# A change to a kernel

A Trainium2 kernel in raw Bass. Each change is traced through the code before it is run; then its result is given, and at the end why.

## The inputs

The reference program's inputs, by name, type and shape:

~~~text
x: float32 [16, 256, 256]
ctx_1024: float32 [16, 256, 256]
g_xattn: float32 [1]
g_ffn: float32 [1]
L0_xattn_w_q: float32 [256, 256]
L0_xattn_b_q: float32 [256]
L0_xattn_w_k: float32 [256, 256]
L0_xattn_b_k: float32 [256]
L0_xattn_w_v: float32 [256, 256]
L0_xattn_b_v: float32 [256]
L0_xattn_w_o: float32 [256, 256]
L0_xattn_b_o: float32 [256]
L0_ffn_conf_w: float32 [8, 256]
L0_ffn_conf_b: float32 [8]
L0_ffn_gate_w: float32 [8, 1024, 256]
L0_ffn_up_w: float32 [8, 1024, 256]
L0_ffn_down_w: float32 [8, 256, 1024]
L0_ffn_wealth: float32 [8]
~~~

## The kernel

This version passes the check below. Parts that the changes do not touch are left out, as marked.

~~~python
import concourse.bass as bass
from concourse import mybir
from contextlib import ExitStack
BATCHES, SEQ, D = 16, 256, 256
HEADS, DK = 16, 16
EXPERTS, INNER = 8, 1024
P = 128
TOKENS = BATCHES * SEQ
HC = D // P
QT = SEQ // P
SLOT = 32
GROUPS = HEADS * SLOT // P
# ... lines 13 to 23 left out
COMB = D
TOKCOL = D + EXPERTS
# ... lines 26 to 30 left out
WCOLS = 3 * HC * INNER
# ... lines 32 to 39 left out
def build_program(nc, x, ctxT, wq, wk, wv, wo, bq, bk, bv, bo, confT, conf_b, wealth, g_attn, g_ffn,
                  gate_T, up_T, down_T, ident, tri, expert_row, expert_no, token_no, ones_at, pick_rows, pad_rows, out):
    disp = nc.dram_tensor("dispatched", [EXPERTS * REGION, ROW], fp32, kind="Internal").ap()
    with ExitStack() as keep:
        def sb(stack, name, shape, dt=fp32):
            return stack.enter_context(nc.sbuf_tensor(name, shape, dt))
# ... lines 46 to 60 left out
        *attention, attention_over = attention_stage(nc, sb, sem, load_third, stage, disp, out, x, ctxT, wq, wk, wv, wo,
# ... lines 62 to 66 left out
        def _(sp):
            attention[0](sp)
            experts[0](sp)
# ... lines 70 to 85 left out
class Alone:
    def __init__(self, eng, name, seen):
        self.eng, self.seen, self.register = eng, seen, eng.alloc_register(name)
    def wait_ge(self, semaphore, value):
        if not isinstance(value, int):
            self.eng.reg_mov(self.register, value)
            value = self.register
        self.eng.wait_ge(*self.seen)
        self.eng.wait_ge(semaphore, value)
def attention_stage(nc, sb_in, sem, load_third, stage, disp, out, x, ctxT, wq, wk, wv, wo,
                    bq, bk, bv, bo, confT, conf_b, wealth, g_attn, g_ffn, ident, tri,
                    expert_row, expert_no, token_no, ones_at, pick_rows, pad_rows, idn, pads, s_padded, counts, tiles):
    with ExitStack() as own:
        def sb(name, shape, dt=fp32):
            return sb_in(own, name, shape, dt)
        x_all = sb("x_all", [P, BATCHES, QT, D])
        cT = [sb(f"ctxT{i}", [P, HC, SEQ]) for i in range(2)]
        wq_s = sb("wq_s", [P, HC, D])
# ... lines 104 to 109 stand in the diff
        bo_s = sb("bo_s", [P, D])
        conf_s = sb("conf_s", [P, HC, EXPERTS])
        cb_s = sb("cb_s", [P, QT, EXPERTS])
        wealth_s = sb("wealth_s", [P, QT, EXPERTS])
        eoff = sb("eoff", [P, QT, EXPERTS])
        eno = sb("eno", [P, QT, EXPERTS])
        tok = sb("tok", [P, BATCHES * QT], i32)
        tri_s = sb("tri_s", [P, P])
        before = sb("before", [P, P], f32r)
        ones = sb("ones", [P, P], f32r)
        gates = sb("gates", [P, 2])
        tg = sb("tg", [P, 2])
        minus_half = sb("minus_half", [P, QT])
        stats = sb("stats", [P, QT, 6])
# ... lines 124 to 130 left out
        xn = sb("xn", [P, QT, D])
        xT = sb("xT", [P, HC, SEQ])
        dense = {what: sb(f"{what}_dense", [P, HC, SEQ]) for what in "QK"}
        high = {what: sb(f"{what}_high", [P, HC, SEQ], f32r) for what in "QK"}
        rest = {what: sb(f"{what}_rest", [P, HC, SEQ], f32r) for what in "QK"}
        q = [sb(f"queries{i}", [P, HPAIRS, SEQ], f32r) for i in range(2)]
        k = [sb(f"keys{i}", [P, HPAIRS, SEQ], f32r) for i in range(2)]
        picks = {what: sb(f"picks_{what}", [P, QT, P], f32r) for what in ("Q high", "Q rest", "K high", "K rest")}
        ones_row = sb("ones_row", [P, 1])
        max_neg = sb("max_neg", [P, QT, HEADS])
        max_rows = sb("max_rows", [HEADS, SEQ], f32r)
        v = [sb(f"values{i}", [P, QT, HEADS, SLOT]) for i in range(2)]
        probs = [sb(f"probs{i}", [P, HPG, QT, SEQ]) for i in range(2)]
        oS = sb("oS", [P, GROUPS, SEQ])
        rsum = sb("rsum", [P, QT, HEADS])
        on = sb("on", [P, QT, D])
        oT = sb("oT", [P, HC, SEQ])
        row = [sb(f"row{i}", [P, QT, ROW]) for i in range(2)]
        x2T = sb("x2T", [P, HC, SEQ])
# ... lines 150 to 154 left out
        bqs = sb("bqs", [P, HC])
# ... lines 156 to 163 left out
        ed = sb("ed", [P, QT])
        w1 = sb("w1", [P, QT])
        s8 = sb("s8", [P, QT, EXPERTS])
        sum2 = sb("sum2", [P, QT])
        c8 = sb("c8", [P, QT, EXPERTS])
        w2 = sb("w2", [P, QT])
        posf = sb("posf", [P, 2, QT])
        posi = sb("posi", [P, 2, QT], i32)
        scores = own.enter_context(nc.psum_tensor("scores", [P, HPP * QT, SEQ], fp32))
        maxps = own.enter_context(nc.psum_tensor("maxps", [P, 2, QT, SEQ], fp32))
        pv = own.enter_context(nc.psum_tensor("pv", [P, 512], fp32))
        misc = own.enter_context(nc.psum_tensor("misc", [P, MISC, 2, 256], fp32))
        names = """x_loaded x_rest_loaded ctx_loaded consts_loaded pads_loaded pads_stored consts_made constants_ready
            misc_written ln_stats ln_chain ln_scaled ln_done ln2_chain ln2_stats ln2_scaled
# ... lines 178 to 184 stand in the diff
        BACK = ["TO0", "TO1", "TN", "WO", "TX2", "LG"]
        FULL = ["V", "TO0", "TO1", "K", "TX", "TN", "WO", "RK", "Q", "TX2", "MT", "LG"]
        class Use:
            def __init__(self, order, before, rounds=None):
                self.order, self.before = order, before
                self.phase, self.rounds = (before % MISC, before // MISC) if rounds is None else (0, rounds)
            def place(self, what):
                n = self.phase + self.order.index(what)
                return n % MISC, self.rounds + n // MISC
            def bank(self, what):
                return misc[:, self.place(what)[0]]
            def freed(self, what):
                return misc_read[self.place(what)[0]]
            def free(self, eng, what):
                n, uses = self.place(what)
                if not (isinstance(uses, int) and uses == 0):
                    eng.wait_ge(misc_read[n], uses)
            def written(self, eng, what):
                eng.wait_ge(s["misc_written"], self.before + (self.order.index(what) + 1))
# ... lines 204 to 208 left out
        def units_before(b):
            last = isinstance(b, int) and b == BATCHES - 1
            return b * len(UNITS) + (2 * len(STACKS) if not last else len(STACKS))
        def unit(b, what):
            order = [n for n in UNITS if n not in STACKS] if isinstance(b, int) and b >= BATCHES - 2 else UNITS
            return units_before(b) + order.index(what)
        def has_two_homes(b):
            return isinstance(b, int) and b == BATCHES - 1
# ... lines 217 to 224 left out
        PRO0 = Use(["TX", "K", "Q"], 0)
        PRO1 = Use(["V", "TX", "K", "Q", "MT"], after_all(PRO0))
# ... lines 227 to 235 left out
        ITER14 = Use(without(AHEAD), after_all(full_use(BATCHES - 3)))
# ... lines 237 to 239 left out
        def over_batches(eng, body):
            body(0, 0, ITER0, True, True, False, False)
            body(1, 1, ITER1, True, True, True, False)
            with eng.Fori(1, BATCHES // 2 - 1) as i:
                for b, par in ((i * 2, 0), (i * 2 + 1, 1)):
                    body(b, par, full_use(b), True, True, True, True)
            body(BATCHES - 2, 0, ITER14, False, True, True, True)
            body(BATCHES - 1, 1, ITER15, False, False, True, True)
        def of_batch(b, t):
            return x_all[:, bass.ds(b, 1), t, :].rearrange("p o d -> p (o d)")
        def is_first(b):
            return isinstance(b, int) and b == 0
# ... lines 252 to 260 left out
        def attention_over(eng):
            eng.wait_ge(s["counted"], 1)
            eng.wait_ge(s["second_ready"], BATCHES + 1)
            eng.wait_ge(s["scattered"], BATCHES * 16 * 2 * QT)
            eng.wait_ge(s["x2_stored"], 16 * BATCHES)
# ... lines 266 to 272 left out
        def sync_attention(sp):
            def load_x(b, loaded="x_loaded"):
                sp.dma_start(x_all[:, b], x[b].rearrange("(t p) d -> p t d", p=P)).then_inc(s[loaded], 16)
            def load(of_all, name):
                for to, of in of_all:
                    sp.dma_start(to, of).then_inc(s[name], 16)
            def load_ctx(b, par):
                if not is_first(b):
                    sp.wait_ge(s["ctx_loaded"], b * 16)
                sp.dma_start(cT[par][:], ctxT[bass.ds(b, 1)].rearrange("o (c p) s -> p (o c) s", p=P)).then_inc(s["ctx_loaded"], 16)
            load_x(0)
            first = ((idn[:], ident), (wk_s[:], wk.rearrange("(c p) n -> p c n", p=P)), (bk_s[:], bk),
# ... lines 285 to 287 left out
            load_ctx(0, 0)
            load(first[1:], "first_loaded")
            load(((probs[0][:, :, 0, :], pick_rows),), "picks_loaded")
            load_ctx(1, 1)
            sp.wait_ge(s["x_loaded"], 16)
            load_x(1)
            consts = ((wv_s[:], wv.rearrange("(c p) n -> p c n", p=P)), (bv_s[:], bv),
# ... lines 295 to 299 left out
            assert len(consts) == NCONST
            load(consts, "consts_loaded")
            load(((pads[:], pad_rows),), "pads_loaded")
            def store_shift(b, par, use):
                use.read(sp, "MT")
                for u in range(HPP):
                    row_ = u * STACK + SHIFT
                    sp.dma_start(q[par][row_:row_ + 1].bitcast(fp32), max_rows[u * HPAIRS:(u + 1) * HPAIRS].bitcast(fp32)).then_inc(s["shifted"], 16)
            for b in range(2, BATCHES):
                load_x(b, "x_rest_loaded")
            store_shift(0, 0, PRO1)
            sp.wait_ge(s["pads_loaded"], 16)
            sp.dma_start(out[TOKENS:], pads[:, 0:D]).then_inc(s["pads_stored"], 16)
            def store_residual(b, use):
                use.read(sp, "WO")
# ... lines 315 to 323 stand in the diff
                    store_shift(b + 1, 1 - par, use)
            over_batches(sp, body)
            store_residual(BATCHES - 1, EPILOGUE)
            pad_experts(sp, range(0, EXPERTS, 2))
            sp.wait_ge(s["x2_stored"], 16 * BATCHES)
            sp.wait_ge(s["pads_stored"], 16)
        def tensor_attention(pe):
            mm = nc.tensor.matmul
            def turn(source, what, use):
                use.free(pe, what)
                for t in range(QT):
                    for c in range(HC):
                        last = nc.tensor.transpose(use.bank(what)[:, c, t * P:(t + 1) * P], source[:, t, c * P:(c + 1) * P], idn[:])
                last.then_inc(s["misc_written"], 1)
# ... lines 338 to 340 left out
            def project(weights, source, what, use):
                use.free(pe, what)
                for o in range(HC):
                    for c in range(HC):
                        last = mm(use.bank(what)[:, o, :], weights[:, c, o * P:(o + 1) * P], source[:, c, :], start=c == 0, stop=c == HC - 1)
                last.then_inc(s["misc_written"], 1)
            def project_q(use):
                use.read(pe, "TX")
                project(wq_s, xT, "Q", use)
            def project_k(b, par, use):
                pe.wait_ge(s["ctx_loaded"], b * 16 + 16)
                project(wk_s, cT[par], "K", use)
            def project_v(par, use):
                use.free(pe, "V")
# ... lines 355 to 360 stand in the diff
                    pe.wait_ge(s["unit_read"], n)
            def stack(b, what, c, n):
                if c == 0:
                    pe.wait_ge(s["q_split" if what == "Q" else "k_split"], b + 1)
                write_unit(n)
                for i in range(QT):
                    for part, source in (("high", high), ("rest", rest)):
                        for half in range(HPP):
                            r = slice(half * STACK, (half + 1) * STACK)
                            last = mm(scores[:, half * QT + i, :], picks[f"{what} {part}"][r, i, :], source[what][r, c, :],
                                      start=part == "high", stop=part == "rest")
                last.then_inc(s["unit_written"], 1)
            def max_scores(b, par, pair, units):
                if pair == 0:
                    pe.wait_ge(s["unit_read"], units)
                if not (is_first(b) and pair == 0):
                    pe.wait_ge(s["max_taken"], b * HPAIRS + pair)
                for t in range(QT):
                    for u in range(HPP):
                        r = slice(u * STACK, u * STACK + SHIFT)
                        last = mm(maxps[:, u, t, :], q[par][r, pair, t * P:(t + 1) * P], k[par][r, pair, :], start=True, stop=True)
                last.then_inc(s["max_scored"], 1)
            def turn_maxima(b, use):
                pe.wait_ge(s["max_taken"], b * HPAIRS + HPAIRS)
                use.free(pe, "MT")
                for t in range(QT):
                    last = nc.tensor.transpose(use.bank("MT")[0:HEADS, 0, t * P:(t + 1) * P], max_neg[:, t, :], idn[:])
                last.then_inc(s["misc_written"], 1)
            def score(b, par, pair):
                if pair == 0:
                    pe.wait_ge(s["shifted"], b * (16 * HPP) + 16 * HPP)
                if has_two_homes(b) and pair > 0:
                    if pair == 1:
                        pe.wait_ge(s["max_taken"], BATCHES * HPAIRS)
# ... lines 395 to 398 left out
                for t in range(QT):
                    for u in range(HPP):
                        r = slice(u * STACK, (u + 1) * STACK)
                        last = mm(to[:, u * QT + t, :], k[par][r, pair, t * P:(t + 1) * P], q[par][r, pair, :],
                                  start=True, stop=True)
                last.then_inc(s["unit_written"], 1)
            def weigh(b, par, g):
                pe.wait_ge(s["unit_read"], unit(b, f"S{2 * g + 1}") + 1)
                if not (is_first(b) and g == 0):
                    pe.wait_ge(s["pv_read"], b * GROUPS + g)
                for t in range(QT):
                    for j in range(HPG):
                        last = mm(pv[j * SLOT:(j + 1) * SLOT, 0:SEQ], v[par][:, t, g * HPG + j, :], probs[g % 2][:, j, t, :],
                                  start=t == 0, stop=t == QT - 1)
                last.then_inc(s["pv_done"], 1)
            def turn_heads(b, t, use):
                if t == 0:
                    pe.wait_ge(s["pv_read"], b * GROUPS + GROUPS)
                use.free(pe, f"TO{t}")
                for g in range(GROUPS):
                    last = nc.tensor.transpose(use.bank(f"TO{t}")[:, g // 2, (g % 2) * P:(g % 2 + 1) * P], oS[:, g, t * P:(t + 1) * P], idn[:])
                last.then_inc(s["misc_written"], 1)
# ... lines 421 to 423 left out
            def attn_out(use):
                use.read(pe, "TN")
                use.free(pe, "WO")
                for t in range(QT):
                    for c in range(HC):
                        last = mm(use.bank("WO")[:, t, :], oT[:, c, t * P:(t + 1) * P], wo_s[:, c, :], start=c == 0, stop=c == HC - 1)
                last.then_inc(s["misc_written"], 1)
# ... lines 431 to 433 left out
            def logits(use):
                use.read(pe, "TX2")
                use.free(pe, "LG")
                for t in range(QT):
                    for c in range(HC):
                        last = mm(use.bank("LG")[:, t, 0:EXPERTS], x2T[:, c, t * P:(t + 1) * P], conf_s[:, c, :], start=c == 0, stop=c == HC - 1)
                last.then_inc(s["misc_written"], 1)
            def ranks(b, use):
                pe.wait_ge(s["masks_ready"], b + 1)
                use.free(pe, "RK")
                for t in range(QT):
                    mm(use.bank("RK")[:, t, 0:EXPERTS], before[:], m12[:, t, :], start=True, stop=False)
                    if t == 1:
                        mm(use.bank("RK")[:, t, 0:EXPERTS], ones[:], m12[:, 0, :], start=False, stop=False)
                    last = mm(use.bank("RK")[:, t, 0:EXPERTS], ones[:], macc[:], start=False, stop=True)
                last.then_inc(s["misc_written"], 1)
# ... lines 450 to 461 left out
            turn_x(1, PRO1)
            max_scores(0, 0, 0, len(STACKS))
            project_k(1, 1, PRO1)
            max_scores(0, 0, 1, len(STACKS))
            project_q(PRO1)
            for pair in range(2, HPAIRS):
                max_scores(0, 0, pair, len(STACKS))
                if pair < 6:
                    stack_first(1, STACKS[pair - 2])
            turn_maxima(0, PRO1)
            def body(b, par, use, ahead, nxt, back, late):
                def max_of_next(pair):
                    if nxt:
                        max_scores(b + 1, 1 - par, pair, units_before(b))
# ... lines 476 to 483 stand in the diff
                score(b, par, 0)
# ... lines 485 to 492 stand in the diff
                    turn_x(b + 2, use)
                if back:
                    turn_normed(use)
                score(b, par, 2)
                weigh(b, par, 0)
                score(b, par, 3)
                max_of_next(3)
                if back:
                    attn_out(use)
                score(b, par, 4)
                max_of_next(4)
                if late:
                    ranks(b - 2, use)
                stack_ahead("K0")
                weigh(b, par, 1)
                score(b, par, 5)
                if ahead:
                    project_q(use)
                max_of_next(5)
                score(b, par, 6)
                weigh(b, par, 2)
                max_of_next(6)
                score(b, par, 7)
                if back:
                    turn_x2(b - 1, 1 - par, use)
                max_of_next(7)
                stack_ahead("K1")
                weigh(b, par, 3)
                if nxt:
                    turn_maxima(b + 1, use)
                stack_ahead("Q0")
# ... lines 524 to 529 stand in the diff
            turn_heads(last_batch, 1, EPILOGUE)
            turn_normed(EPILOGUE)
            attn_out(EPILOGUE)
            ranks(last_batch - 1, EPILOGUE)
            turn_x2(last_batch, last_batch % 2, EPILOGUE)
            logits(EPILOGUE)
            ranks(last_batch, EPILOGUE2)
            pe.wait_ge(s["rows_ready"], BATCHES)
            EPILOGUE2.free(pe, "COUNT")
            mm(EPILOGUE2.bank("COUNT")[:, 0, 0:EXPERTS], ones[:], macc[:], start=True, stop=True).then_inc(s["misc_written"], 1)
        def scalar_attention(act):
            def exps(b, pair):
                act.wait_ge(s["unit_written"], unit(b, f"S{pair}") + 1)
                g = pair // 2
                if not (is_first(b) and g < 2):
# ... lines 545 to 558 left out
            def norm_x2(b, par):
                act.wait_ge(s["ln2_scaled"], b + 1)
                if not (isinstance(b, int) and b < 2):
                    act.wait_ge(s["scattered"], (b - 1) * (16 * 2 * QT))
                for t in range(QT):
                    nc.scalar.activation(row[par][:, t, 0:D], of_batch(b, t), ACT.Identity, bias=shift2[:, t:t + 1],
                                         scale=rstd2[:, t:t + 1]).then_inc(s["ln2_done"], 1)
            def read_whole(to, what, use):
                use.written(act, what)
                nc.scalar.activation(to, use.bank(what)[:], ACT.Copy).then_inc(use.freed(what), 1)
            def read_dense(b, what, bias, scale, use):
                use.written(act, what)
                if not is_first(b):
                    act.wait_ge(s["q_split" if what == "Q" else "k_split"], b)
                for c in range(HC):
                    last = nc.scalar.activation(dense[what][:, c, :], use.bank(what)[:, c, :], ACT.Identity, bias=bias[:, c:c + 1], scale=scale)
# ... lines 575 to 577 left out
            def read_k(b, use):
                read_dense(b, "K", bk_s, 1.0, use)
            def read_pv(b, g):
                act.wait_ge(s["pv_done"], b * GROUPS + (g + 1))
                nc.scalar.activation(oS[:, g, :], pv[:, 0:SEQ], ACT.Copy).then_inc(s["pv_read"], 1)
# ... lines 583 to 588 left out
            def high_part(b, what, use):
                use.read(act, what)
                if not is_first(b):
                    act.wait_ge(s["unit_written"], first_stack_unit(b - 1, what + "1") + 1)
                nc.scalar.activation(high[what][:], dense[what][:], ACT.Copy).then_inc(s["high_chain"], 1)
# ... lines 594 to 596 left out
            for b, use in ((0, PRO0), (1, PRO1)):
# ... lines 598 to 600 left out
                high_part(b, "K", use)
# ... lines 602 to 608 left out
            def body(b, par, use, ahead, nxt, back, late):
                def stack_ahead(what):
                    if ahead:
                        read_stack(par, what[0], int(what[1]), unit(b, what))
                if ahead:
# ... lines 614 to 616 left out
                if ahead:
# ... lines 618 to 630 left out
                if ahead:
# ... lines 632 to 647 left out
            second_weight(BATCHES - 2)
            norm_x2(BATCHES - 1, (BATCHES - 1) % 2)
            read_whole(x2T[:], "TX2", EPILOGUE)
            sigmoid(EPILOGUE)
            second_weight(BATCHES - 1)
            nc.scalar.activation(ez[:], z[:], ACT.Silu).then_inc(s["second_ready"], 1)
            pad_experts(act, range(1, EXPERTS, 2))
        def vector_attention(dve):
            V = nc.vector
            alone = Alone(dve, "dve_awaited", (s["x_loaded"], 16))
# ... lines 658 to 660 left out
            def stats_x(b):
                if isinstance(b, int) and b < 2:
                    dve.wait_ge(s["x_loaded"], b * 16 + 16)
                else:
                    dve.wait_ge(s["x_rest_loaded"], 16 * (BATCHES - 2))
                if not is_first(b):
                    alone.wait_ge(s["ln_stats"], b)
                link = chain(alone, "ln_chain", QT, b)
                for t in range(QT):
                    link(V.bn_stats(stats[:, t, :], of_batch(b, t)))
                if not is_first(b):
                    alone.wait_ge(s["ln_done"], b * QT)
# ... lines 673 to 675 left out
            def norm_heads(b, t, use):
                use.written(dve, f"TO{t}")
                heads = use.bank(f"TO{t}")[:].rearrange("p a (h c) -> p (a h) c", c=SLOT)
                V.reciprocal(rsum[:, t, :], heads[:, :, DK]).then_inc(s["sums_inverted"], 1)
                dve.wait_ge(s["sums_inverted"], b * QT + (t + 1))
                V.tensor_tensor(on[:, t, :].rearrange("p (h d) -> p h d", d=DK), heads[:, :, 0:DK],
                                rsum[:, t, :].unsqueeze(2).to_broadcast([P, HEADS, DK]), ALU.mult).then_inc(use.freed(f"TO{t}"), 1)
            def residual(b, use):
                use.written(dve, "WO")
                dve.wait_ge(s["bias_added"], b + 1)
                if not is_first(b):
                    dve.wait_ge(s["ln2_done"], b * QT)
                xb = x_all[:, bass.ds(b, 1)].rearrange("p o t d -> p (o t d)")
                V.scalar_tensor_tensor(xb, use.bank("WO")[:].rearrange("p t d -> p (t d)"), tg[:, 0:1], xb,
                                       ALU.mult, ALU.add).then_inc(use.freed("WO"), 1)
                use.read(alone, "WO")
                link = chain(alone, "ln2_chain", QT, b)
                for t in range(QT):
                    link(V.bn_stats(stats2[:, t, :], of_batch(b, t)))
# ... lines 695 to 700 stand in the diff
                    last = V.tensor_tensor(v[par][:, t, :, 0:DK], use.bank("V")[:, t, :].rearrange("p (h d) -> p h d", d=DK),
                                           bv_s[:].rearrange("p (h d) -> p h d", d=DK), ALU.add)
                last.then_inc(use.freed("V"), 1)
            def maxima(b, pair):
                dve.wait_ge(s["max_scored"], b * HPAIRS + (pair + 1))
                to = max_neg[:].rearrange("p t (u n) -> p u t n", u=HPP)[:, :, :, pair]
                V.tensor_reduce(to, maxps[:], AX.X, ALU.max, negate=True).then_inc(s["max_taken"], 1)
            def read_maxima(b, use):
                use.written(dve, "MT")
                if not is_first(b):
                    dve.wait_ge(s["shifted"], b * (16 * HPP))
                V.tensor_copy(max_rows[:], use.bank("MT")[0:HEADS, 0, :]).then_inc(use.freed("MT"), 1)
            def read_logits(b, use):
                use.written(dve, "LG")
                V.tensor_tensor(z[:], use.bank("LG")[:, :, 0:EXPERTS], cb_s[:], ALU.add).then_inc(use.freed("LG"), 1)
# ... lines 716 to 726 left out
            def second_choice(b):
# ... lines 728 to 730 left out
                V.tensor_tensor(dv[:], v2[:], v1[:], ALU.subtract)
# ... lines 732 to 736 left out
            def positions(b, par, use):
                use.written(dve, "RK")
                if not is_first(b):
                    dve.wait_ge(s["scattered"], b * (16 * 2 * QT))
                V.tensor_tensor(u8[:], use.bank("RK")[:, :, 0:EXPERTS], eoff[:], ALU.add).then_inc(use.freed("RK"), 1)
# ... lines 742 to 761 left out
            def rest_part(b, what):
                dve.wait_ge(s["high_chain"], b * 2 + (1 if what == "K" else 2))
                V.tensor_tensor(rest[what][:], dense[what][:], high[what][:].bitcast(fp32),
                                ALU.subtract).then_inc(s["q_split" if what == "Q" else "k_split"], 1)
            stats_x(0)
            dve.wait_ge(s["picks_loaded"], 16)
            for n, what in enumerate("QK"):
                for m, part in enumerate(("high", "rest")):
# ... lines 770 to 773 left out
            V.memset(v[1][:], 1.0)
            V.memset(macc[:].bitcast(fp32), 0.0)
            rest_part(0, "K")
            for rows in row:
                V.memset(rows[:, :, D:], 0.0)
            rest_part(0, "Q")
            V.memset(ones[:].bitcast(fp32), 1.0).then_inc(s["constants_ready"], 1)
            dve.wait_ge(s["constants_ready"], 1)
            dve.wait_ge(s["consts_loaded"], 16 * NCONST)
            dve.wait_ge(s["consts_made"], 2)
            V.tensor_copy(before[:], tri_s[:])
            read_v(0, PRO1)
            for pair in range(HPAIRS):
                maxima(0, pair)
                if pair == 1:
# ... lines 789 to 794 stand in the diff
                    if nxt:
                        maxima(b + 1, pair)
                if ahead:
                    stats_x(b + 2)
                if nxt:
                    read_v(1 - par, use)
                max_of_next(0)
                if back:
                    norm_heads(b - 1, 0, use)
                max_of_next(1)
                if back:
                    norm_heads(b - 1, 1, use)
                max_of_next(2)
                if late:
                    first_choice(b - 2)
# ... lines 810 to 820 left out
                if nxt:
# ... lines 822 to 825 left out
            b = BATCHES - 1
# ... lines 827 to 836 left out
            EPILOGUE2.written(dve, "COUNT")
            link = chain(dve, "count_chain", 2, 0)
            link(V.tensor_copy(counts[:], EPILOGUE2.bank("COUNT")[:, 0, 0:EXPERTS]))
            link(V.tensor_scalar(tiles[:], EPILOGUE2.bank("COUNT")[:, 0, 0:EXPERTS], float(TILE - 1 - FIRST), None, ALU.add))
            V.tensor_single_scalar(tiles[:], tiles[:], TILE.bit_length() - 1, ALU.arith_shift_right).then_inc(s["counted"], 1)
            dve.wait_ge(s["counted"], 1)
        def gpsimd_attention(pool):
            G = nc.gpsimd
            alone = Alone(pool, "pool_awaited", (s["half_made"], 1))
            def scale_of(b, name, stats_ready, mv_, rstd_, shift_, done):
                alone.wait_ge(s[stats_ready], b + 1)
                link = chain(alone, name, 3, b)
                link(G.tensor_scalar(rstd_[:], mv_[:, :, 1], EPS, None, ALU.add))
                link(G.tensor_tensor(rstd_[:], rstd_[:], minus_half[:], ALU.pow))
                link(G.tensor_tensor(shift_[:], mv_[:, :, 0], rstd_[:], ALU.mult))
                G.tensor_scalar(shift_[:], shift_[:], -1.0, None, ALU.mult).then_inc(s[done], 1)
            def scale_x(b):
                scale_of(b, "scale_chain", "ln_stats", mv, rstd, shift, "ln_scaled")
            def add_bias(b):
# ... lines 856 to 861 stand in the diff
                    alone.wait_ge(s["unit_written"], units)
                G.tensor_copy(high[what][:], dense[what][:]).then_inc(s["high_chain"], 1)
                alone.wait_ge(s["high_chain"], b * 2 + (1 if what == "K" else 2))
                G.tensor_tensor(rest[what][:], dense[what][:], high[what][:].bitcast(fp32),
                                ALU.subtract).then_inc(s["q_split" if what == "Q" else "k_split"], 1)
            def scatter(b, par):
                alone.wait_ge(s["rows_ready"], b + 1)
                for t in range(QT):
                    for c in range(2):
                        pool.indirect_dma_start(disp, bass.IndirectOffsetOnAxis(posi[:, c, t:t + 1], axis=0),
                                                row[par][:, t, :], None).then_inc(s["scattered"], 16)
            G.memset(minus_half[:], -0.5).then_inc(s["half_made"], 1)
            pool.wait_ge(s["half_made"], 1)
            scale_x(0)
            scale_x(1)
            pool.wait_ge(s["first_loaded"], 16 * NFIRST)
            pool.wait_ge(s["ctx_loaded"], 32)
# ... lines 879 to 881 left out
            pool.wait_ge(s["consts_made"], 2)
            G.tensor_scalar(bo_s[:], bo_s[:], tg[:, 0:1], None, ALU.mult).then_inc(s["values_made"], 1)
            pool.wait_ge(s["values_made"], 1)
            add_bias(0)
            add_bias(1)
            def body(b, par, use, ahead, nxt, back, late):
                if ahead:
                    scale_x(b + 2)
                    split(b + 2, "K", use, units_before(b) + (UNITS.index("K1") + 1 - len(UNITS)))
                if back:
                    scale_of(b - 1, "scale2_chain", "ln2_stats", mv2, rstd2, shift2, "ln2_scaled")
                if ahead:
                    split(b + 2, "Q", use, units_before(b))
                if late:
# ... lines 896 to 901 stand in the diff
            scatter(BATCHES - 1, (BATCHES - 1) % 2)
        return sync_attention, tensor_attention, scalar_attention, vector_attention, gpsimd_attention, attention_over
def expert_stage(nc, sb_in, sem, load_third, disp, out, idn, tiles, stage, s_stage, s_hi, s_split, s_padded, attention_over):
    with ExitStack() as own:
        def sb(name, shape, dt=fp32):
            return sb_in(own, name, shape, dt)
        stages = [stage] + [sb(f"stage{i}", [P, WCOLS]) for i in range(1, STAGES)]
        split = sb("w_split", [P, 2, WCOLS], f32r)
        hi, lo = split[:, 0, :], split[:, 1, :]
        xg = sb("xg", [P, TT, ROW])
        x_hi = sb("x_hi", [P, HC, TILE], f32r)
        x_lo = sb("x_lo", [P, HC, TILE], f32r)
        x_full = sb("x_full", [P, HC, FIRST])
        silu = [sb(f"silu{i}", [P, 2, TILE]) for i in range(2)]
# ... lines 916 to 921 left out
        y = sb("y", [P, TT, D])
        y_rest = sb("y_rest", [P, TT, D])
# ... lines 924 to 926 left out
        turned = own.enter_context(nc.psum_tensor("turned", [P, HC, TILE], fp32))
# ... lines 928 to 954 left out
        def weights(of, mat):
            return of[:, mat * third:(mat + 1) * third].rearrange("p (c n) -> p c n", c=IC if mat == 2 else HC)
        def wait_stage(eng, e, n):
            eng.wait_ge(s_stage[e % STAGES][n], 16 * (e // STAGES + 1))
        def over_tiles(eng, name, first, rest, before_rest=None):
            r = eng.alloc_register(name)
            eng.reg_mov(r, 0)
            for e in range(EXPERTS):
# ... lines 963 to 965 left out
                with eng.If(count > 0):
                    if before_rest:
                        before_rest(e)
                    with eng.Fori(0, count) as j:
                        done = eng.snap(r)
                        rest(e, j, done, done + (e + 1))
                        eng.reg_add(r, r, 1)
            return eng.snap(r)
        def over_tiles_hinted(eng, name, first, rest, before_rest):
# ... lines 975 to 977 left out
            for e in range(EXPERTS):
# ... lines 979 to 985 left out
                with nc.body(body, valid_engines=[eng.engine]):
                    before_rest(e)
                    with eng.Fori(0, count) as j:
                        done = eng.snap(r)
                        rest(e, j, done, done + (e + 1))
# ... lines 991 to 993 left out
        def is_zero(n):
            return isinstance(n, int) and n == 0
        def sync_experts(sp):
            def load_rows(first_row):
                sp.dma_start(xg[:], disp[bass.ds(first_row, TILE)].rearrange("(t p) d -> p t d", p=P)).then_inc(s_rows, 16)
            def first(e, r, n):
                if not is_zero(n):
                    sp.wait_ge(s_noted, n)
                if e < 2:
                    sp.wait_ge(s_padded[e], 16 if e == 0 else 16 * (EXPERTS - 1))
                load_rows(e * REGION)
            def rest(e, j, r, n):
                sp.wait_ge(s_noted, n)
                load_rows(j * TILE + (e * REGION + FIRST))
            attention_over(sp)
            done = over_tiles(sp, "sp_count", first, rest)
            sp.wait_ge(s_noted, done + EXPERTS)
            load_rows(0)
        def tensor_experts(pe):
            mm = nc.tensor.matmul
            def turn_rows(after_load):
                pe.wait_ge(s_rows, after_load)
                for t in range(TT):
                    for c in range(HC):
                        last = nc.tensor.transpose(turned[:, c, t * P:(t + 1) * P], xg[:, t, c * P:(c + 1) * P], idn[:])
                last.then_inc(s_turned, 1)
            def gate_up(pair, n):
                pe.wait_ge(s_made, n * PAIRS + (pair + 1))
                for mat, bank in ((0, gate[pair % 2]), (1, up[pair % 2])):
                    for i in range(2):
                        cols = slice((2 * pair + i) * P, (2 * pair + i + 1) * P)
                        terms = [(w, r, c) for w, r in ((hi, x_hi), (hi, x_lo), (lo, x_hi)) for c in range(HC)]
                        for m, (w, r, c) in enumerate(terms):
                            last = mm(bank[:, i, :], weights(w, mat)[:, c, cols], r[:, c, :],
                                      start=m == 0, stop=m == len(terms) - 1)
                last.then_inc(s_pair, 1)
            def contract(pair, r_before, n):
# ... lines 1031 to 1033 left out
                for i in (2 * pair, 2 * pair + 1):
                    for t in range(TT):
                        rows, cols = slice(t * P, (t + 1) * P), slice(2 * third + i * D, 2 * third + (i + 1) * D)
                        mm(down[t][:].rearrange("p (n d) -> p n d", n=2), h_hi[:, i, rows], split[:, :, cols],
                           start=i == 0, stop=False, skip_group_check=True)
                        last = mm(down[t][:, 0:D], h_lo[:, i, rows], hi[:, cols],
# ... lines 1040 to 1042 left out
            def rest(e, j, r, n):
# ... lines 1044 to 1056 left out
            def first_gate_up(e, half, n):
                pe.wait_ge(s_made, n * PAIRS + (half + 1))
                w = stages[e % STAGES]
                for mat, bank in ((0, gate[half]), (1, up[half])):
                    if half == 0:
                        wait_stage(pe, e, mat)
                    for c in range(HC):
                        last = mm(bank[:].rearrange("p a b -> p (a b)"), x_full[:, c, :],
                                  weights(w, mat)[:, c, half * (INNER // 2):(half + 1) * (INNER // 2)],
                                  start=c == 0, stop=c == HC - 1)
# ... lines 1067 to 1074 left out
            def first_contract(e, half, pieces):
                pe.wait_ge(s_flipped, 2 * e + half + 1)
                w = weights(stages[e % STAGES], 2)
                for i in pieces:
                    at = half * (IC // 2) + i
                    last = mm(down[0][:, 0:D], hT[half][:, i, :], w[:, at, :], start=at == 0, stop=at == IC - 1)
# ... lines 1081 to 1095 left out
            over_tiles_hinted(pe, "pe_count", first, rest, before_rest)
        def scalar_experts(act):
# ... lines 1098 to 1101 left out
            def rest(e, j, r, n):
# ... lines 1103 to 1130 left out
            over_tiles(act, "act_count", first, rest)
        def vector_experts(dve):
            V = nc.vector
            def rest_of_rows(done):
                dve.wait_ge(s_xhi, done)
                V.tensor_tensor(x_lo[:], turned[:], x_hi[:].bitcast(fp32), ALU.subtract).then_inc(s_xlo, 1)
# ... lines 1137 to 1150 left out
            def rest(e, j, r, n):
                note_rows(e)
                dve.wait_ge(s_flipped, 2 * e + 2)
                for pair in range(PAIRS):
# ... lines 1155 to 1157 left out
                    V.tensor_tensor(h_lo[:, 2 * pair:2 * pair + 2, :], h[pair % 2][:],
                                    h_hi[:, 2 * pair:2 * pair + 2, :].bitcast(fp32), ALU.subtract).then_inc(s_hlo, 1)
                next_rows(r, n, e + 1)
                for t in range(TT):
                    V.tensor_scalar(y_rest[:, t, :], down[t][:, D:2 * D], weight[:, t:t + 1], None, ALU.mult).then_inc(s_y_rest, 1)
                for t in range(TT):
                    dve.wait_ge(s_y_rest, r * TT + (t + 1))
                    V.scalar_tensor_tensor(y[:, t, :], down[t][:, 0:D], weight[:, t:t + 1], y_rest[:, t, :],
                                           ALU.mult, ALU.add).then_inc(s_y, 1)
            def first(e, r, n):
                def rest_of_weights(*halves):
                    for m, half in halves:
                        dve.wait_ge(s_hi, len(HALVES) * e + HALVES.index((m, half)) + 1)
                        V.tensor_tensor(lo[:, part(m, half)], stages[e % STAGES][:, part(m, half)],
                                        hi[:, part(m, half)].bitcast(fp32), ALU.subtract).then_inc(s_split[m], 1)
# ... lines 1173 to 1184 left out
                V.tensor_scalar(y[:, 0, :], down[0][:, 0:D], weight[:, 0:1], None, ALU.mult).then_inc(s_y, TT)
# ... lines 1186 to 1188 left out
            over_tiles(dve, "dve_count", first, rest)
        def gpsimd_experts(pool):
            alone = Alone(pool, "pool_awaited2", (s_stage[0][0], 16))
            def wait_added(firsts, r, t=0):
                alone.wait_ge(s_added, r * (16 * TT) + 16 * (t + 1))
# ... lines 1194 to 1201 left out
            def first(e, r, n):
                if 0 < e and e + STAGES - 1 < EXPERTS:
                    alone.wait_ge(s_down, n)
# ... lines 1205 to 1212 left out
            def rest(e, j, r, n):
# ... lines 1214 to 1218 left out
            done = over_tiles(pool, "pool_count", first, rest)
            wait_added(EXPERTS, done)
        return sync_experts, tensor_experts, scalar_experts, vector_experts, gpsimd_experts
def kernel(x, ctx_1024, g_xattn, g_ffn, L0_xattn_w_q, L0_xattn_b_q, L0_xattn_w_k, L0_xattn_b_k,
           L0_xattn_w_v, L0_xattn_b_v, L0_xattn_w_o, L0_xattn_b_o, L0_ffn_conf_w, L0_ffn_conf_b,
           L0_ffn_gate_w, L0_ffn_up_w, L0_ffn_down_w, L0_ffn_wealth):
    import numpy as np
    import concourse.bacc as bacc
    from concourse.bass_utils import run_bass_kernel_spmd
    def a(value):
        return np.asarray(value)
    blocks = P // DK
    heads = [blocks * c + i for c in range(HC) for i in range(blocks)]
    def head_columns(w):
        return np.ascontiguousarray(w.reshape(HEADS, DK, D)[heads].reshape(D, D).T)
    def head_rows(b):
        return np.ascontiguousarray(b.reshape(HEADS, DK)[heads].reshape(HC, P).T)
    def on_partitions(row, repeat=1):
        return np.ascontiguousarray(np.broadcast_to(np.tile(row.reshape(-1), repeat), (P, row.size * repeat)))
    def by_partition(w):
        e, rows, cols = w.shape
        return np.ascontiguousarray(w.transpose(0, 2, 1).reshape(e, cols // P, P, rows).transpose(0, 2, 1, 3).reshape(e, P, -1))
    pad_rows = np.zeros((P, ROW), np.float32)
    pad_rows[:, TOKCOL] = np.arange(TOKENS, TOKENS + P, dtype=np.int32).view(np.float32)
    pick_rows = np.zeros((P, 2, 2, QT, P), np.float32)
    for n, terms in enumerate((((0, 2), (1,)), ((0, 1), (2,)))):
        for part in range(2):
            for i in range(BLOCKS):
                for u in range(HPP):
                    for term in terms[part]:
                        for dim in range(DK):
                            pick_rows[DK * (HPP * i + u) + dim, n, part, i % QT, STACK * u + DK * term + dim] = 1
    ones_at = np.zeros((P, 1), np.float32)
    ones_at[SHIFT::STACK] = 1
# ... lines 1253 to 1259 stand in the diff
        "wo": np.ascontiguousarray(a(L0_xattn_w_o).T),
        "bq": head_rows(a(L0_xattn_b_q)),
        "bk": head_rows(a(L0_xattn_b_k)),
        "bv": on_partitions(a(L0_xattn_b_v)),
        "bo": on_partitions(a(L0_xattn_b_o)),
        "confT": np.ascontiguousarray(a(L0_ffn_conf_w).T),
        "conf_b": on_partitions(a(L0_ffn_conf_b), QT),
        "wealth": on_partitions(a(L0_ffn_wealth), QT),
        "g_attn": on_partitions(a(g_xattn)),
        "g_ffn": on_partitions(a(g_ffn)),
        "gate_T": by_partition(a(L0_ffn_gate_w)),
        "up_T": by_partition(a(L0_ffn_up_w)),
        "down_T": by_partition(a(L0_ffn_down_w)),
        "ident": np.eye(P, dtype=np.float32),
        "tri": np.triu(np.ones((P, P), np.float32), 1),
        "expert_row": on_partitions(experts * REGION, QT),
        "expert_no": on_partitions(experts, QT),
        "token_no": np.ascontiguousarray(np.arange(TOKENS, dtype=np.int32).reshape(-1, P).T),
        "ones_at": ones_at,
        "pick_rows": pick_rows.reshape(P, HPG, SEQ),
# ... lines 1280 to 1284 left out
    out = nc.dram_tensor("out", [TOKENS + P, D], fp32, kind="ExternalOutput").ap()
    build_program(nc, out=out, **handles)
    result = run_bass_kernel_spmd(nc, [arrays], core_ids=[0])
    return result.results[0]["out"][:TOKENS].reshape(BATCHES, SEQ, D)
~~~

## The check

Each version is built for the chip and then run in the instruction-level simulator with its race detector on. The run must end, and the outputs must be finite and agree with the reference within bounds. A version can fail by a data race, a semaphore race, a deadlock, NaN or inf, wrong values, a read of memory that it has not written, or a refusal by the build. The simulator fills memory that was never written with NaN and refuses most reads of bytes that still belong to an earlier tile.

## Change 1, to the kernel above

~~~diff
--- before.py
+++ after.py
@@ -104,6 +104,10 @@
         wk_s = sb("wk_s", [P, HC, D])
         wv_s = sb("wv_s", [P, HC, D])
         wo_s = sb("wo_s", [P, HC, D])
+        w_high = {what: sb(f"w{what}_high", [P, HC, D], f32r) for what in "kv"}
+        w_rest = {what: sb(f"w{what}_rest", [P, HC, D], f32r) for what in "kv"}
+        c_high = [sb(f"ctx_high{i}", [P, HC, SEQ], f32r) for i in range(2)]
+        c_rest = [sb(f"ctx_rest{i}", [P, HC, SEQ], f32r) for i in range(2)]
         bq_s = sb("bq_s", [P, HC])
         bk_s = sb("bk_s", [P, HC])
         bv_s = sb("bv_s", [P, D])
@@ -178,7 +182,7 @@
             ln2_done bias_added q_split k_split high_chain unit_written unit_read first_loaded picks_loaded picks_ready half_made shifted max_scored max_taken pv_done pv_read
             sums_inverted x2_stored sigmoid_half_ready route_chain masks_ready second_ready
             rows_chain rows_ready scattered count_chain counted values_made
-            scale_chain scale2_chain""".split()
+            scale_chain scale2_chain ctx_high_made ctx_split w_high_made w_split""".split()
         s = {n: sem(n) for n in names}
         misc_read = [sem(f"misc_read{n}") for n in range(MISC)]
         AHEAD, NEXT, LATE = ["K", "TX", "Q"], ["V", "MT"], ["RK"]
@@ -315,9 +319,15 @@
                 sp.dma_start(out[bass.ds(b * SEQ, SEQ)].rearrange("(t p) d -> p t d", p=P),
                              x_all[:, bass.ds(b, 1)].rearrange("p o t d -> p (o t) d")).then_inc(s["x2_stored"], 16)
             def body(b, par, use, ahead, nxt, back, late):
-                if ahead:
+                if isinstance(b, int) and ahead:
                     sp.wait_ge(s["misc_written"], use.before)
                     load_ctx(b + 2, par)
+                    if b == 1:
+                        use.written(sp, "V")
+                        load_ctx(b + 3, 1 - par)
+                elif ahead:
+                    sp.wait_ge(s["ctx_split"], b - 1)
+                    load_ctx(b + 3, 1 - par)
                 if back:
                     store_residual(b - 1, use)
                 if nxt:
@@ -355,6 +365,24 @@
                 for t in range(QT):
                     for c in range(HC):
                         last = mm(use.bank("V")[:, t, :], cT[par][:, c, t * P:(t + 1) * P], wv_s[:, c, :], start=c == 0, stop=c == HC - 1)
+                last.then_inc(s["misc_written"], 1)
+            def three_terms(high, rest, high2, rest2):
+                return [(l, r, c) for l, r in ((high, high2), (high, rest2), (rest, high2)) for c in range(HC)]
+            def project_k_in_parts(b, par, use):
+                pe.wait_ge(s["ctx_split"], b - 2)
+                use.free(pe, "K")
+                terms = three_terms(w_high["k"], w_rest["k"], c_high[par], c_rest[par])
+                for o in range(HC):
+                    for n, (l, r, c) in enumerate(terms):
+                        last = mm(use.bank("K")[:, o, :], l[:, c, o * P:(o + 1) * P], r[:, c, :], start=n == 0, stop=n == len(terms) - 1)
+                last.then_inc(s["misc_written"], 1)
+            def project_v_in_parts(b, par, use):
+                pe.wait_ge(s["ctx_split"], b - 2)
+                use.free(pe, "V")
+                terms = three_terms(c_high[par], c_rest[par], w_high["v"], w_rest["v"])
+                for t in range(QT):
+                    for n, (l, r, c) in enumerate(terms):
+                        last = mm(use.bank("V")[:, t, :], l[:, c, t * P:(t + 1) * P], r[:, c, :], start=n == 0, stop=n == len(terms) - 1)
                 last.then_inc(s["misc_written"], 1)
             def write_unit(n):
                 if not (isinstance(n, int) and n == 0):
@@ -476,8 +504,10 @@
                 def stack_ahead(what):
                     if ahead:
                         stack(b + 2, what[0], int(what[1]), unit(b, what))
-                if nxt:
+                if isinstance(b, int) and b < 2:
                     project_v(1 - par, use)
+                elif nxt:
+                    project_v_in_parts(b + 1, 1 - par, use)
                 max_of_next(0)
                 if back:
                     turn_heads(b - 1, 0, use)
@@ -485,8 +515,10 @@
                 if back:
                     turn_heads(b - 1, 1, use)
                 max_of_next(1)
-                if ahead:
+                if isinstance(b, int) and ahead:
                     project_k(b + 2, par, use)
+                elif ahead:
+                    project_k_in_parts(b + 2, par, use)
                 score(b, par, 1)
                 max_of_next(2)
                 if ahead:
@@ -524,6 +556,7 @@
                 if back:
                     logits(use)
                 stack_ahead("Q1")
+            pe.wait_ge(s["w_split"], 2)
             over_batches(pe, body)
             last_batch = BATCHES - 1
             turn_heads(last_batch, 0, EPILOGUE)
@@ -695,6 +728,10 @@
                 for t in range(QT):
                     last = V.bn_aggr(mv2[:, t, :], stats2[:, t, :])
                 last.then_inc(s["ln2_stats"], 1)
+            def split_weights(n, what, raw):
+                V.tensor_copy(w_high[what][:], raw[:]).then_inc(s["w_high_made"], 1)
+                dve.wait_ge(s["w_high_made"], n + 1)
+                V.tensor_tensor(w_rest[what][:], raw[:], w_high[what][:].bitcast(fp32), ALU.subtract).then_inc(s["w_split"], 1)
             def read_v(par, use):
                 use.written(dve, "V")
                 for t in range(QT):
@@ -789,6 +826,8 @@
                     rest_part(1, "K")
                 if pair == 2:
                     rest_part(1, "Q")
+                if pair >= 6:
+                    split_weights(pair - 6, "kv"[pair - 6], (wk_s, wv_s)[pair - 6])
             read_maxima(0, PRO1)
             def body(b, par, use, ahead, nxt, back, late):
                 def max_of_next(pair):
@@ -856,6 +895,12 @@
                 pool.wait_ge(s["ln_done"], b * QT + QT)
                 xb = x_all[:, bass.ds(b, 1)].rearrange("p o t d -> p (o t) d")
                 G.tensor_tensor(xb, xb, bo_s[:].unsqueeze(1).to_broadcast([P, QT, D]), ALU.add).then_inc(s["bias_added"], 1)
+            def split_ctx(c, par, use):
+                alone.wait_ge(s["ctx_loaded"], c * 16 + 16)
+                use.written(alone, "V")
+                G.tensor_copy(c_high[par][:], cT[par][:]).then_inc(s["ctx_high_made"], 1)
+                alone.wait_ge(s["ctx_high_made"], c - 2)
+                G.tensor_tensor(c_rest[par][:], cT[par][:], c_high[par][:].bitcast(fp32), ALU.subtract).then_inc(s["ctx_split"], 1)
             def split(b, what, use, units):
                 use.read(alone, what)
                 if not is_first(b):
@@ -896,6 +941,10 @@
                     scatter(b - 2, par)
                 if ahead:
                     add_bias(b + 2)
+                if isinstance(b, int) and b == 1:
+                    split_ctx(3, 1, use)
+                if ahead and not is_first(b):
+                    split_ctx(b + 3, 1 - par, use)
             over_batches(pool, body)
             scale_of(BATCHES - 1, "scale2_chain", "ln2_stats", mv2, rstd2, shift2, "ln2_scaled")
             scatter(BATCHES - 2, BATCHES % 2)
@@ -1253,7 +1302,7 @@
     experts = np.arange(EXPERTS, dtype=np.float32)
     arrays = {
         "x": a(x),
-        "ctxT": np.ascontiguousarray(a(ctx_1024).transpose(0, 2, 1)),
+        "ctxT": np.ascontiguousarray(a(ctx_1024)[[*range(BATCHES), BATCHES - 1]].transpose(0, 2, 1)),
         "wq": head_columns(a(L0_xattn_w_q)),
         "wk": head_columns(a(L0_xattn_w_k)),
         "wv": np.ascontiguousarray(a(L0_xattn_w_v).T),
~~~

### Trace

1. The diff, in order.
 - Tiles `w_high`, `w_rest` (k, v) and `c_high`, `c_rest` (two slots each), all f32r.
 - Semaphores `ctx_high_made`, `ctx_split`, `w_high_made`, `w_split`.
 - SP `body`: context loads run three batches ahead from b=1 on.
 - PE: `three_terms`, `project_k_in_parts`, `project_v_in_parts` into the "K" and "V" banks of `misc`.
 - PE `body`: V in parts from b=2, K in parts inside the Fori.
 - PE: wait `w_split` >= 2 before `over_batches`.
 - DVE: `split_weights`, called at prologue pairs 6 and 7.
 - Pool: `split_ctx`, called twice in body 1 and once per later ahead body.
 - Host: `ctxT` gets a 17th batch, a copy of batch 15.

2. Space. Each new tile is HC*256*4 = 2048 bytes per partition, and there are eight: 16 KiB. The printed large tiles are x_all 32, q and k 32, stage 24 (WCOLS*4), probs 16, dense/high/rest 12, v 8, the four weights 8, and about 40 of smaller ones. That is near 170 KiB, then 186, against about 208 usable. The hidden tiles prevent an exact total, but the gap is not close.

3. Context indices on SP. The prologue loads 0 into slot 0 and 1 into slot 1. Body 0 loads 2 into slot 0. Body 1 loads 3 into slot 1, then 4 into slot 0. Body 2 loads 5 into slot 1, body 3 loads 6 into slot 0, and body 13 loads 16 into slot 0. Body 14 has ahead False and is an int, so it loads nothing. Batch 16 exists because the host list has 17 entries; how `handles` takes its shapes is left out. Each load waits `ctx_loaded` >= 16*b, so two loads never share the count in flight.

4. Does a load overwrite raw context that is still read?
 - Load 3 (slot 1, old batch 1) waits `misc_written` >= `use.before` of ITER1, which includes body 0's V of batch 1.
 - Load 4 (slot 0, old batch 2) waits `use.written(sp, "V")` in ITER1. That V is `project_v(0)`, the last raw reader of batch 2; K of batch 2 ran in body 0.
 - Load 5 (slot 1, old batch 3) waits `ctx_split` >= 1, so both Pool reads of batch 3 are over.

5. Load 5 has one more possible reader: in body 1 PE still runs `project_k(3, 1)` on raw `cT[1]`, and split 3 waits only for V, which PE writes before K. Is this a race? Between the two loads SP runs `store_residual(0, use)` in body 1 (back is True), whose first line is `use.read(sp, "WO")`. The WO bank is read only after PE's `attn_out`, which follows `project_k` in PE order, and the Trainium skill page on TensorE states that matmuls start and end in program order. SP therefore issues load 5 after that K. From load 6 on, the only raw reader is the split.

6. Split counts on Pool. Body 1 runs `split_ctx(3, 1)`: it waits `ctx_loaded` 64 and V of ITER1, then `ctx_high_made` reaches 1 and `ctx_split` 1. Next `split_ctx(4, 0)` waits 80 and brings both to 2. Body 2 splits 5 into slot 1 (count 3), body 12 splits 15 (13), and body 13 splits 16 (14). The formula c-2 matches each. The wait on `ctx_high_made` between copy and subtraction orders the read of `c_high` after its write.

7. PE waits. Body 2's V is batch 3, slot 1, wait >= 1; its K is batch 4, slot 0, wait >= 2. Body 3's V is batch 4, slot 0, >= 2; its K is batch 5, slot 1, >= 3. Body 13's K is batch 15, >= 13. Body 14 takes `elif nxt`: V of batch 15, slot 1, >= 13. Body 15 has nxt False. Every batch read in parts was split under that count.

8. Are split tiles overwritten early? Split 5 into slot 1 replaces batch 3, whose only reader on PE is body 2's V; `use.written(alone, "V")` there waits for it. Split 6 into slot 0 replaces batch 4: K read it in body 2, V in body 3, and split 6 waits for body 3's V. Split 16 replaces batch 14 after body 13's V, and batch 15 in slot 1 stays for body 14. Closed by the V wait.

9. Can Pool, SP and PE stall in a ring? Split 4 in body 1 needs load 4, which needs V of body 1 from raw data already loaded. PE's K of body 1 needs load 3, issued at the start of SP's body 1. PE's K of body 2 needs Pool's end of body 1: `add_bias(3)`, then the two splits, fed by batch 3's normalisation and by body 1's Q. K of body 3 needs split 5 at Pool's end of body 2, hence load 5 and `scatter(0)`, which rests on ranks PE issues in body 2. Nothing printed points from a Pool body to the next PE body. Parts of the ACT and DVE bodies are left out, but their printed items consume the same body's units.

10. `split_weights`. At pair 6 DVE reads `wk_s`, with no printed wait of its own on `first_loaded`. Is it loaded? `rest_part(0, "K")` earlier waited on `high_chain`, which follows ACT's `read_k`, which follows PE's K projection from `wk_s`; that projection's own load wait is in left-out lines. `wv_s` is in `consts`, and DVE waited `16 * NCONST` before the pair loop. The copy and the subtraction are separated by `w_high_made` >= 1 and then 2. `w_split` reaches 2 after pair 7; PE waits for it after `turn_maxima(0)`, while DVE needs only PE's already issued max scores. No ring.

11. Matmul legality and sums. K: stationary `w_high["k"]` 128 columns, moving `c_high` 256, six terms per o. V: stationary 128 context columns, moving 256 weight columns. Both write one 2 KiB `misc` bank, halves in turn. Per the Trainium skill page on PSUM, a second `first_mm` clears bits, not data; the first half is already complete, so it survives. high*high + high*rest + rest*high drops only the rest*rest term, so values stay near fp32. One `misc_written` increment per projection is kept. All operands are f32r, written by DVE or Pool in SBUF, and Pool touches no PSUM.

12. After the attention stage its memory is freed. Split 16's `ctx_split` 14 has no waiter. Could it overlap the expert tiles? Pool's body 14 and the epilogue run `scale_of` and `scatter` later; each Q7 core is in order and a later compute instruction completes only when all cores finish. `ln2_scaled` of batch 15 therefore implies split 16 is finished, and ACT's `second_ready` comes behind it. Load 16 was waited for by split 16. `attention_over` waits `second_ready` and all scatters.

13. Weighing. No fault survives. The riskiest new access is load 5 over raw batch 3, closed by `use.read(sp, "WO")` in body 1; next is split 16, closed by Pool order. What remains uncertain is left-out code and the exact space. The forecast is a pass.

Verdict before the run: it passes the check (chance of passing: 85 in 100).

### Result

The version passed the check. It also gave the right result on a Trainium2 chip.

## Why change 1 passed

A near version failed with a data race:

~~~text
RaceCondition: Single-core race (core 0)
READ(ctx_high1) without proper synchronization with prior op WRITE(ctx_high1) which is Pool instruction #43, but this READ is only synchronized with Pool instructions through #41.
Prior Instruction I-7924 :  PL TensorCopy wait:S[misc_written]>=14 out=[dt.float32r@ctx_high1_set:[[512, 128], [1, 512]]] in=[dt.float32@ctxT1_set:[[512, 128], [1, 512]]]  update:S[ctx_high_made]++1
[cut]
~~~

From that version to this one:

~~~diff
--- before.py
+++ after.py
@@ -377,5 +377,6 @@
                         last = mm(use.bank("K")[:, o, :], l[:, c, o * P:(o + 1) * P], r[:, c, :], start=n == 0, stop=n == len(terms) - 1)
                 last.then_inc(s["misc_written"], 1)
-            def project_v_in_parts(par, use):
+            def project_v_in_parts(b, par, use):
+                pe.wait_ge(s["ctx_split"], b - 2)
                 use.free(pe, "V")
                 terms = three_terms(c_high[par], c_rest[par], w_high["v"], w_rest["v"])
@@ -507,5 +508,5 @@
                     project_v(1 - par, use)
                 elif nxt:
-                    project_v_in_parts(1 - par, use)
+                    project_v_in_parts(b + 1, 1 - par, use)
                 max_of_next(0)
                 if back:
~~~

The easiest place to break is the first V made from split context, in body 2. Body 1 projected K of batch 3 from raw `cT[1]`, so PE has not yet waited on any split of that batch. V comes before K in body 2, so K's own wait there comes too late for it. The line that holds is `pe.wait_ge(s["ctx_split"], b - 2)` in `project_v_in_parts`; with b = 3 it asks for 1. That increment sits on Pool's subtraction into `c_rest[1]`. The subtraction is issued after a wait on `ctx_high_made`, so it covers the copy into `c_high[1]` too.

The near version lacked that line and the `b` argument. Its message names a Pool TensorCopy from ctxT1 into ctx_high1 that waits for `misc_written` >= 14. PRO0 makes 3 writes, PRO1 5 and body 0 five, so 14 is V of body 1, and the copy is `split_ctx(3, 1)`. The reading instruction is cut. It is likely V of body 2, because K there reads slot 0. In later bodies the previous body's K has already waited for the same batch.

The rule comes from the code and the message: a reader on another engine needs a wait that covers the write, for instance on the writer's own increment or, as here with the subtraction, on that of a later compute instruction of the writer's engine.

The trace in hindsight. The forecast was right. Step 7 decided it: "Body 2's V is batch 3, slot 1, wait >= 1", with step 6 supplying count 1 for that split. Step 13 ranked load 5 as riskiest and not this V, although it had closed both. The pass settles the doubts about space, the shape of `handles` with 17 batches, and a ring between Pool and PE in this build and run. Step 2's total, step 9's ACT and DVE bodies, and step 10's load wait for `wk_s` rested on left-out lines; step 5 also relies on `Use.read`, whose body is left out.

To carry over. When a projection moves from raw data to copies split by another engine, find the first trip that reads each copy and check that a wait for that batch's split stands before it; a wait in a later call of the same body does not cover it.
